# A change to a kernel

A Trainium2 kernel in raw Bass. Each change is traced through the code before it is run; then its result is given, and at the end why.

## The inputs

From the reference program:

~~~python
kernel_name = 'mk_recurrent_d2_jaxref_r8_e56ce1'
~~~

The reference program's inputs, by name, type and shape:

~~~text
L0_attn_x: float32 [4, 512, 128]
L0_attn_Wq: float32 [128, 128]
L0_attn_Wk: float32 [128, 128]
L0_attn_Wv: float32 [128, 128]
L0_attn_Wo: float32 [128, 128]
L0_attn_bo: float32 [128]
L0_attn_lambda_q1: float32 [8]
L0_attn_lambda_k1: float32 [8]
L0_attn_lambda_q2: float32 [8]
L0_attn_lambda_k2: float32 [8]
L0_attn_delta_gain: float32 [8]
L0_attn_cos_head_delta: float32 [8]
L0_attn_cos_logit_scale_raw: float32 []
L0_attn_subln_weight: float32 [16]
L0_ffn_Wqkv: float32 [384, 128]
L0_ffn_bqkv: float32 [384]
L0_ffn_Wo: float32 [128, 128]
L0_ffn_bo: float32 [128]
L0_ffn_g1: float32 [128]
L0_ffn_be1: float32 [128]
L0_ffn_g2: float32 [128]
L0_ffn_be2: float32 [128]
L0_ffn_Wg: float32 [8, 128]
L0_ffn_W1: float32 [8, 128, 512]
L0_ffn_b1: float32 [8, 512]
L0_ffn_W2: float32 [8, 512, 128]
L0_ffn_b2: float32 [8, 128]
L1_attn_in_proj_w: float32 [4, 512, 128]
L1_attn_conv_w: float32 [4, 256, 4]
L1_attn_conv_b: float32 [4, 256]
L1_attn_x_proj_w: float32 [4, 40, 256]
L1_attn_dt_proj_w: float32 [4, 256, 8]
L1_attn_dt_proj_b: float32 [4, 256]
L1_attn_A_log: float32 [4, 256, 16]
L1_attn_D: float32 [4, 256]
L1_attn_out_proj_w: float32 [4, 128, 256]
L1_ffn_router_w: float32 [8, 128]
L1_ffn_rg: float32 [8, 128, 512]
L1_ffn_ru: float32 [8, 128, 512]
L1_ffn_rd: float32 [8, 512, 128]
L1_ffn_sg: float32 [128, 1024]
L1_ffn_su: float32 [128, 1024]
L1_ffn_sd: float32 [1024, 128]
~~~

## The kernel

This version passes the check below. Parts that the changes do not touch are left out, as marked.

~~~python
import concourse.bass as bass
from concourse import mybir
from contextlib import ExitStack
fp32 = mybir.dt.float32
bf16 = mybir.dt.bfloat16
u32 = mybir.dt.uint32
ALU = mybir.AluOpType
ACT = mybir.ActivationFunctionType
AX = mybir.AxisListType
P = 128
B, N, D = 4, 512, 128
T = B * N
# ... lines 13 to 32 left out
def build_stages(nc, A, out):
    keep = ExitStack()
    with keep:
        def sb(stack, name, shape, dtype=fp32):
            return stack.enter_context(nc.sbuf_tensor(name, shape, dtype))
        XT = sb(keep, "XT", [P, B, 512])
        ident = sb(keep, "ident_sb", [P, P])
# ... lines 40 to 44 left out
        w_in = sb(keep, "w_in", [P, 512])
# ... lines 46 to 56 left out
        with keep0:
# ... lines 58 to 79 left out
            def load_part(sp, h, i, part, done):
                rows = bass.ds(h * 16 + 8 * part, 8)
                for at, src, k in ((0, 0, 3), (3, 0, 2), (5, 0, 1)):
                    sp.dma_start(qst[i][64 * part + 8 * at:64 * part + 8 * (at + k), :], qk_dram[0, src:src + k, rows, :]).then_inc(done, 16)
                for at, src, k in ((0, 0, 3), (3, 1, 2), (5, 2, 1)):
                    sp.dma_start(kst[i][64 * part + 8 * at:64 * part + 8 * (at + k), :],
                                 qk_dram[1, src:src + 1, rows, :].broadcast_to([k, 8, T])).then_inc(done, 16)
            st1 = ExitStack()
            with st1:
# ... lines 89 to 128 left out
                s_qkt, s_hi, s_r1, s_mid, s_loq, s_lok, s_qkst, s_z, s_hl = map(sem, ("qkT_in_psum", "hi_ready", "rest_ready", "mid_ready", "low_q_ready", "low_k_ready", "parts_stored", "stacks_cleared", "first_heads_loaded"))
# ... lines 130 to 133 left out
                with nc.Block() as block:
# ... lines 135 to 148 left out
                    def _(sp):
                        for b in range(B):
                            sp.dma_start(X[:, 4 * b:4 * b + 4, :], A["x"][b].rearrange("(k p) d -> p k d", p=P)).then_inc(s_x[b], 16)
                        for dst, src in first_loads:
                            sp.dma_start(dst, src).then_inc(s_w, 16)
                        for dst, src in small_loads:
                            sp.dma_start(dst, src).then_inc(s_w2, 16)
                        for dst, src in loads:
                            sp.dma_start(dst, src).then_inc(s_w3, 16)
# ... lines 158 to 165 left out
                        sp.wait_ge(s_z, 4)
# ... lines 167 to 311 left out
                    def _(pool):
# ... lines 313 to 333 left out
                        for stack in (qst[0], kst[0], qst[1], kst[1]):
                            nc.gpsimd.memset(stack[32:64, :], 0.0).then_inc(s_z, 1)
                        pool.wait_ge(s_z, 4)
# ... lines 337 to 350 left out
                    def _(act):
                        act.preload_act_table(ACT.Sqrt)
                        def keep_xnt(nb):
                            act.wait_ge(s_xnt_ps, nb + 1)
                            nc.scalar.activation(xnT[:, :].rearrange("p (b n c) -> p n b c", n=4, c=P)[:, nb, :, :],
                                                 psum[6 + nb % 2][:, :].rearrange("p (b c) -> p b c", c=P), ACT.Copy).then_inc(s_xnt, 1)
                        def keep_qkv(nb):
                            for i in range(4 * nb, 4 * nb + 4):
                                act.wait_ge(s_proj, i + 1)
                                nc.scalar.activation(qkv[:, 4 * (i % 4) + i // 4, :], psum[2 * (i % 3)][:, 0:3 * D], ACT.Copy).then_inc(s_qkv, 1)
# ... lines 361 to 365 left out
                        def high(b):
                            for n, w in enumerate("qk"):
                                act.wait_ge(s_qkt, 2 * b + n + 1)
                                nc.scalar.activation(columns(parts[w, 0], b), psum[4 + n][:, :], ACT.Copy).then_inc(s_hi, 1)
                        def middle(b):
                            for n, w in enumerate("qk"):
                                act.wait_ge(s_r1, 2 * b + n + 1)
                                nc.scalar.activation(columns(parts[w, 1], b), rest[w][:, :], ACT.Copy).then_inc(s_mid, 1)
                        def keep_ot(b):
                            act.wait_ge(s_o, 4 * b + 4)
                            nc.scalar.activation(columns(xnT, b), psum[b % 2][:, :], ACT.Copy).then_inc(s_ot, 1)
# ... lines 377 to 384 left out
                        def keep_yt(b):
                            act.wait_ge(s_yt_ps, b + 1)
                            nc.scalar.activation(columns(Y1T, b), psum[2 + b % 2][:, :], ACT.Copy).then_inc(s_yt, 1)
# ... lines 388 to 409 left out
                        nc.scalar.activation(v_tok[:, :, :], qkv[:, :, 2 * D:3 * D], ACT.Copy).then_inc(s_ach, 1)
# ... lines 411 to 533 left out
            with st2:
# ... lines 535 to 567 left out
                sem = lambda name: st2.enter_context(nc.semaphore(name))
# ... lines 569 to 583 left out
                with nc.Block() as block:
                    @block.sync
                    def _(sp):
                        for dst, src in ((starts[:, :], A["tile_starts"].partition_broadcast(P)), (blocks[:, :], A["blocks"].partition_broadcast(P)),
                                         (lane[:, :], A["lane"]), (below[:, :], A["below"])):
                            sp.dma_start(dst, src).then_inc(s_cst, 16)
# ... lines 590 to 682 left out
                    def _(pe):
# ... lines 684 to 709 left out
                        def turn_block(q, k):
# ... lines 711 to 713 left out
                            nc.tensor.transpose(bank_e[:, 0, :], xb[k % 2][:, :], ident[:, :]).then_inc(s_xt, 1)
# ... lines 715 to 778 left out
                    def _(act):
# ... lines 780 to 796 left out
                        def keep(q, u):
                            act.wait_ge(s_pvd, unit(q, u + 1))
                            act.wait_ge(s_pvt, unit(q, u))
                            nc.scalar.activation(pvs[:, :], bank_pv[:, :], ACT.Copy).then_inc(s_pvs, 1)
                        def keep_in(q, k):
                            act.wait_ge(s_xt, blk(q, k + 1))
                            nc.scalar.activation(xbT[:, :], bank_e[:, 0, :], ACT.Copy).then_inc(s_xk, 1)
                        def keep_out(q, k):
                            act.wait_ge(s_dn, blk(q, k + 1))
                            act.wait_ge(s_es[k % 2], loaded(q, k))
                            nc.scalar.activation(eo[k % 2][:, :], bank_e[:, 0, :], ACT.Copy).then_inc(s_ek, 1)
# ... lines 808 to 902 left out
            with st3:
# ... lines 904 to 922 left out
                sem = lambda name: st3.enter_context(nc.semaphore(name))
# ... lines 924 to 930 left out
                with nc.Block() as block:
# ... lines 932 to 958 left out
                    def _(act):
# ... lines 960 to 964 left out
                        def silu(b):
                            act.wait_ge(s_zz, b + 1)
                            nc.scalar.activation(part(gg, b), part(z, b), ACT.Silu).then_inc(s_gg, 1)
                        def keep_x(b):
                            act.wait_ge(s_turned, 6 + b)
                            nc.scalar.activation(XT[:, b, :], bank[4 + b][:, :, :].rearrange("p t d -> p (t d)"), ACT.Copy).then_inc(s_kept, 1)
                        act.preload_act_table(ACT.Sqrt)
                        act.wait_ge(s_turned, 1)
                        nc.scalar.activation(maskT[:, :], bank[0][:, 0, :], ACT.Copy).then_inc(s_kept, 1)
# ... lines 974 to 980 left out
                        for b in range(B):
                            act.wait_ge(s_turned, b + 2)
                            nc.scalar.activation(yT[:, 512 * b:512 * b + 512], bank[b % 2][:, :, :].rearrange("p t d -> p (t d)"), ACT.Copy, scale=sub_col[:, 0:1]).then_inc(s_kept, 1)
# ... lines 984 to 994 left out
                    def _(pe):
                        nc.tensor.transpose(bank[0][:, 0, :], mask0[:, :, :].rearrange("p t e -> p (t e)"), ident[:, :]).then_inc(s_turned, 1)
# ... lines 997 to 1084 left out
        with st4:
# ... lines 1086 to 1129 left out
            sem = lambda name: st4.enter_context(nc.semaphore(name))
# ... lines 1131 to 1141 left out
            with nc.Block() as block:
                @block.sync
                def _(sp):
                    for dst, src in ((w_r[:, :], A["w_router"]), (below[:, :], A["below"])):
                        sp.dma_start(dst, src).then_inc(s_wr, 16)
                    for dst, src in ((w_sg[:, :], A["w_sg"]), (w_su[:, :], A["w_su"]), (w_sd[:, :, :], A["w_sd"])):
                        sp.dma_start(dst, src).then_inc(s_w4, 16)
                    def load_for_taps(l):
                        sp.dma_start(w_in[:, :], A["w_in"][l:l + 1].rearrange("o p e -> p (o e)")).then_inc(s_win, 16)
# ... lines 1151 to 1194 left out
                def _(pool):
# ... lines 1196 to 1206 left out
                    for turn, l in enumerate((1, 2, 3, 0)):
# ... lines 1208 to 1210 left out
                        for tap in range(4):
                            nc.gpsimd.tensor_tensor(w_tap[:, tap, :], w_in[:, 0:256], conv_row[:, tap, :], ALU.mult).then_inc(s_wc, 1)
# ... lines 1213 to 1239 left out
                def _(pe):
                    for s in (s_gu, s_od, s_tp, s_gu8, s_ed):
                        pe.sem_inc(s, LEAD)
                    mm = nc.tensor.matmul
# ... lines 1244 to 1248 left out
                    def shared(c):
                        for f in range(8):
                            pe.wait_ge(s_hd, at(c, 8, f - 1))
                            mm(g_bank[f % 2][:, :], w_sg[:, P * f:P * f + P], XT[:, bass.ds(c, 1), :], start=True, stop=True)
                            mm(u_bank[f % 2][:, :], w_su[:, P * f:P * f + P], XT[:, bass.ds(c, 1), :], start=True, stop=True).then_inc(s_gu, 1)
# ... lines 1254 to 1264 left out
                    mm(x_bank[:, 0:P], ones[:, :], cum[0][:, 0:NT, :].rearrange("p t e -> p (t e)"), start=False, stop=True).then_inc(s_rk, 1)
# ... lines 1266 to 1277 left out
                    def experts(q, more):
                        for i in range(2):
# ... lines 1280 to 1282 left out
                            for f in range(4):
                                pe.wait_ge(s_hd8, n(4, f - 1))
                                mm(g_bank[f % 2][:, 0:CAP], w_rg[i][:, P * f:P * f + P], xgT[:, i, :], start=True, stop=True)
                                mm(u_bank[f % 2][:, 0:CAP], w_ru[i][:, P * f:P * f + P], xgT[:, i, :], start=True, stop=True).then_inc(s_gu8, 1)
# ... lines 1287 to 1302 left out
                def _(act):
# ... lines 1304 to 1308 left out
                    def shared(c):
                        for f in range(8):
                            act.wait_ge(s_gu, at(c, 8, f + 1))
                            act.wait_ge(s_hd, at(c, 8, f - 1))
                            nc.scalar.activation(sil[:, f % 2, :], g_bank[f % 2][:, :], ACT.Silu).then_inc(s_si, 1)
                        act.wait_ge(s_od, at(c, 1, 1))
                        nc.scalar.activation(GATE[:, bass.ds(c * 4, 4), :], o_bank[:, :, :], ACT.Copy).then_inc(s_oc, 1)
# ... lines 1316 to 1318 left out
                    def keep_rows(q, i):
                        act.wait_ge(s_tp, at(q, 2, i + 1))
                        act.wait_ge(s_ed, at(q, 2, i - 1))
                        nc.scalar.activation(xgT[:, i, :], x_bank[:, 0:CAP], ACT.Copy).then_inc(s_tc, 1)
                    def experts(q, more):
                        for i in range(2):
                            n = lambda per, k: at(q, 2 * per, i * per + k)
                            for f in range(4):
                                act.wait_ge(s_gu8, n(4, f + 1))
                                act.wait_ge(s_hd8, n(4, f - 1))
                                nc.scalar.activation(sil[:, f % 2, 0:CAP], g_bank[f % 2][:, 0:CAP], ACT.Silu).then_inc(s_si8, 1)
# ... lines 1330 to 1345 left out
                def _(dve):
# ... lines 1347 to 1368 left out
                    for i, src in enumerate((pr, p2)):
                        link(nc.vector.tensor_reduce(cols[:, 3 + i, :], src[:, :, :], AX.X, ALU.max))
                        link(TT(cand[:, :, :], src[:, :, :], wide(cols[:, 3 + i, :]), ALU.is_ge))
# ... lines 1372 to 1433 left out
        with st5:
            UN = 32
            DR, HR, MR, KR = 8, 8, 8, 4
            DIRECT = 3
            y_bank = [st5.enter_context(nc.psum_tensor(f"y_bank{i}", [P, 512], fp32)) for i in range(2)]
            dbx = [st5.enter_context(nc.psum_tensor(f"dbx{i}", [P, 512], fp32)) for i in range(3)]
            slots = st5.enter_context(nc.psum_tensor("slots", [P, 3, 512], fp32))
            slot = [slots[:, i, :] for i in range(3)]
            dt_dram = nc.dram_tensor("dt_turn", [2, 256, 512], fp32).ap()
            bc_dram = nc.dram_tensor("bc_turn", [2, 32, 512], fp32).ap()
            w_xp = sb(st5, "w_xp", [P, 2, 40])
            w_dt = sb(st5, "w_dt", [41, 256])
            pre_cols = sb(st5, "pre_cols", [P, 4])
            w_out = sb(st5, "w_out", [P, 2, D])
            d_all = sb(st5, "d_all", [P, 4, 2])
            d_cur = sb(st5, "d_cur", [P, 2])
# ... lines 1450 to 1459 left out
            du = sb(st5, "du", [P, 2, 2, 512])
            spread = sb(st5, "spread_sb", [P, 4, P])
            zs = sb(st5, "zs", [P, 2, 2, 512])
            dt = sb(st5, "dt", [P, 2, 512])
            duT = sb(st5, "duT", [P, 2, 4, 256])
# ... lines 1465 to 1470 left out
            sem = lambda name: st5.enter_context(nc.semaphore(name))
            s_cst, s_wpre, s_wpost, s_wz, s_zero = map(sem, ("consts5", "pre_weights", "post_weights", "z_weights", "w_dt_cleared"))
            s_xi, s_z, s_xp, s_btp, s_dtp, s_dup, s_op = map(sem, ("xi_in_psum", "z_in_psum", "xproj_in_psum", "bT_in_psum", "dt_in_psum", "duT_in_psum", "out_in_psum"))
            s_xc, s_zs, s_dbc, s_dut, s_bt, s_ab, s_ln, s_out = map(sem, ("xc_ready", "zs_ready", "dbc_ready", "duT_ready", "bT_ready", "abs_and_exp_ready", "softplus_log", "x_of_layer"))
            s_ac, s_dd = map(sem, ("a_negated_and_of_layer", "d_diag_ready"))
            s_dt, s_dtc, s_dun, s_yv = map(sem, ("dt_in_psum_ready", "dt_copied", "du_ready", "yv_ready"))
# ... lines 1477 to 1490 left out
            def wait(engine, semaphore, value):
                if not (isinstance(value, int) and value <= 0):
                    engine.wait_ge(semaphore, value)
            bank_of = [p % 3 for p in range(6)] + [0, 1] + [p % 3 for p in range(24)]
            freed_by = lambda p: max([q for q in range(p) if bank_of[q] == bank_of[p]] + [q - UN for q in range(UN) if bank_of[q] == bank_of[p]])
            first = lambda l, b: isinstance(l, int) and l == 0 and b == 0
# ... lines 1497 to 1501 left out
            for p, (k, g) in enumerate(units):
                if k == DIRECT:
                    hc_after[p] = p + 1
                elif g % 2 == 1:
                    hc_after[p] = hc_after[place[k, g - 1]] = p + 1
            with nc.Block() as block:
                @block.sync
                def _(sp):
# ... lines 1510 to 1515 left out
                    def load_z_part(l):
                        sp.dma_start(w_in[:, 256:512], A["w_in"][bass.ds(l, 1), :, 256:512].rearrange("o p e -> p (o e)")).then_inc(s_wz, 16)
# ... lines 1518 to 1529 left out
                    def spread_rows(dst, n, row, done):
                        for j in range(4):
                            sp.dma_start(dst[32 * j:32 * j + 32, :], bc_dram[n % 2, row + j:row + j + 1].broadcast_to([32, 512])).then_inc(done, 16)
# ... lines 1533 to 1539 left out
                    def spread_dt(l, n):
# ... lines 1541 to 1544 left out
                        if first(l, n - 1):
# ... lines 1546 to 1548 left out
                    def step(l, b):
                        if not first(l, b):
# ... lines 1551 to 1556 left out
                        if b == 3:
                            turn(s_z, at(l, 3, 2, 2))
# ... lines 1559 to 1566 left out
                        if b == 0 and not first(l, b):
# ... lines 1568 to 1599 left out
                def _(pool):
# ... lines 1601 to 1605 left out
                    def scale_by_b(l, n, x):
                        j, kk = x % 4, x // 4
                        if x == 0:
                            wait(pool, s_bx, at(l, n - 1, UN, last_of(2) + 1))
                            pool.wait_ge(s_bt, at(l, n, 1, 1))
                            pool.wait_ge(s_dut, at(l, n, 1, 1))
                            pool.sem_inc(s_turn, 1)
                        nc.gpsimd.tensor_scalar(scaled[:, (n + 1) % 2, kk, :, j, :], duT[:, n % 2, kk, :].rearrange("p (g c) -> p g c", c=32),
                                                BT[:, n % 2, kk, 4 + j:5 + j], 1.0, ALU.mult, ALU.mult).then_inc(s_k[1], 1)
                    def weigh(l, b, p):
                        k, g = units[p]
                        pool.wait_ge(s_sc, at(l, b, UN, p + 1))
                        if k == DIRECT:
                            wait(pool, s_fk, at(l, b, 2, g // 4))
# ... lines 1620 to 1622 left out
                        else:
                            m, q = order_in_main[k, g], place[k, g - 1]
                            if m % 4 == 1:
                                wait(pool, s_fm, at(l, b, 6, m // 4 - 1))
                            if g == 1:
                                pool.wait_ge(s_cb[k], at(l, b, 64, 64))
                            nc.gpsimd.tensor_tensor(hcm[:, (m - 1) % MR:m % MR + 1, :], hs[:, q % HR:p % HR + 1:p - q, :],
                                                    Cc[:, k:k + 1, :].broadcast_to([P, 2, 512]), ALU.mult).then_inc(s_hc, 2)
                    def step(l, b):
# ... lines 1632 to 1642 stand in the diff
                    for x in range(10, 16):
                        nc.gpsimd.tensor_scalar(scaled[:, 0, x // 4, :, x % 4, :], duT[:, 0, x // 4, :].rearrange("p (g c) -> p g c", c=32),
                                                BT[:, 0, x // 4, x % 4:x % 4 + 1], 1.0, ALU.mult, ALU.mult).then_inc(s_k[0], 1)
                    for b in range(4):
                        step(0, b)
                    for l in range(1, 4):
                        for b in range(4):
                            step(l, b)
                @block.tensor
                def _(pe):
                    mm = nc.tensor.matmul
                    def xi(l, n, h, taps, dst=slot):
                        if taps[0] == 0:
                            if h == 1:
                                if layer(l, n) == 0:
                                    pe.wait_ge(s_wc, 16)
                                else:
                                    pe.wait_ge(s_win, 128 + 16 * layer(l, n))
                                if n >= 4:
                                    pe.wait_ge(s_out, at(l, n - 4, 1, 1))
# ... lines 1663 to 1669 stand in the diff
                            last.then_inc(s_xi, 1)
                    def z(l, n, h):
                        wait(pe, s_wz, layer(l, n) * 16)
                        pe.wait_ge(s_dut, at(l, n, 1, 1))
                        if h == 1:
                            wait(pe, s_out, at(l, n, 1, -1))
                        elif not first(l, n) and more(l, n + 1):
                            pe.wait_ge(s_xc, at(l, n + 1, 2, 2))
                        e = 256 + P * h
                        mm(slot[2 * h][:, :], w_in[:, e:e + P], XT[:, n % 4, :], start=True, stop=True).then_inc(s_z, 1)
                    def x_proj(l, n, h):
                        if h == 0:
                            if not first(l, n):
                                pe.wait_ge(s_zs, at(l, n - 1, 1, 1))
                            pe.wait_ge(s_xc, at(l, n, 2, 2))
                            pe.wait_ge(s_wpre, layer(l, n) * 64 + 64)
                        last = mm(slot[2][0:40, :], w_xp[:, h, :], xc[:, n % 2, h, :], start=(h == 0), stop=(h == 1))
                        if h == 1:
                            last.then_inc(s_xp, 1)
                    def turn_b(l, n):
                        pe.wait_ge(s_dbc, at(l, n, 1, 1))
                        for kk in range(4):
                            last = nc.tensor.transpose(slot[2][:, 40 * kk:40 * kk + 40], dbc[0:40, P * kk:P * kk + P], ident[0:40, 0:40])
                        last.then_inc(s_btp, 1)
                    def dt_proj(l, n, h):
                        pe.wait_ge(s_dbc, at(l, n, 1, 1))
                        pe.wait_ge(s_gz, 1)
                        mm(slot[h][:, :], w_dt[:, P * h:P * h + P], dbc[:, :], start=True, stop=True).then_inc(s_dtp, 1)
                    def turn_du(l, n, h):
                        if h == 1:
                            pe.wait_ge(s_bt, at(l, n, 1, 1))
                            wait(pe, s_out, at(l, n - 1, 1, 0))
                        else:
                            pe.wait_ge(s_dtc, at(l, n, 1, 2))
                        pe.wait_ge(s_dun, at(l, n, 2, h + 1))
                        for kk in range(4):
                            last = nc.tensor.transpose(slot[2 * h][:, P * kk:P * kk + P], du[:, n % 2, h, P * kk:P * kk + P], ident[:, :])
                        last.then_inc(s_dup, 1)
                    def out_proj(l, b, h):
                        if h == 0:
                            if more(l, b + 2):
                                pe.wait_ge(s_bt, at(l, b, 1, 3))
                            elif b == 2:
                                pe.wait_ge(s_zs, at(l, 3, 1, 1))
                            wait(pe, s_out, at(l, b, 1, 0))
                            pe.wait_ge(s_yv, at(l, b, 2, 2))
                            pe.wait_ge(s_wpost, l * 16 + (0 if b < 0 else 16))
                        last = mm(slot[2][:, :], w_out[:, h, :], zs[:, b % 2, h, :], start=(h == 0), stop=(h == 1))
                        if h == 1:
                            last.then_inc(s_op, 1)
                    def input_of(l, b, p):
# ... lines 1721 to 1726 left out
                        if first(l, b) and p == 0:
                            pe.wait_ge(s_dcp, 8)
                        wait(pe, s_sc, at(l, b, UN, freed_by(p) + 1))
                        if k == DIRECT:
                            mm(dbx[bank_of[p]][:, :], spread[:, g % 4, :], du[:, b % 2, g // 4, :], start=True, stop=True).then_inc(s_bx, 1)
                        else:
                            for kk in range(4):
                                last = nc.tensor.transpose(dbx[bank_of[p]][:, P * kk:P * kk + P], scaled[:, (b + k) % 2, kk, g, :, :].rearrange("p j c -> p (j c)"), ident[:, :])
                            last.then_inc(s_bx, 1)
                    def start_y(l, b, h):
                        if h == 0:
                            pe.wait_ge(s_dd, l * 2 + 2)
                        wait(pe, s_yv, at(l, b, 2, h - 1))
                        for q in range(4):
                            c = slice(32 * q, 32 * q + 32)
                            last = mm(y_bank[h][c, :], d_diag[:, h, c], xc[:, b % 2, h, :], start=True, stop=False, tile_position=(0, 32 * q), skip_group_check=True)
                        last.then_inc(s_ys, 1)
                    def fold_quad(l, b, k, h):
                        pe.wait_ge(s_hc, at(l, b, UN, weighed(k, 4 * h + 3)))
                        for q in range(4):
                            g = 4 * h + q
                            src = hck[:, g % KR, :] if k == DIRECT else hcm[:, order_in_main[k, g] % MR, :]
                            last = mm(y_bank[h][32 * q:32 * q + 32, :], fold[:, :], src, start=False, stop=((k, h) in ((DIRECT - 1, 0), (DIRECT, 1))), tile_position=(0, 32 * q), skip_group_check=True)
                        last.then_inc(s_fk if k == DIRECT else s_fm, 1)
                    def step(l, b):
                        n = b + 1
                        for v in range(UN):
                            if v == 0 and not first(l, b):
                                z(l, b, 0)
                            input_of(l, b, v)
                            if first(l, b) and v == 2:
                                xi(0, 1, 0, (2, 3), y_bank)
                                for h in (1, 0):
                                    z(0, 0, h)
                            late = 2 if first(l, b) else 0
                            if more(l, n):
                                if v - late in (1, 2):
                                    x_proj(l, n, v - late - 1)
                                if v == (5 if late else 4):
# ... lines 1766 to 1780 stand in the diff
                                if v == 7:
# ... lines 1782 to 1791 stand in the diff
                                fold_quad(l, b, 0, 1)
                            if v == 19:
                                fold_quad(l, b, DIRECT, 0)
                            if v == 20:
# ... lines 1796 to 1799 left out
                    for h in (1, 0):
                        xi(0, 0, h, every)
# ... lines 1802 to 1806 left out
                    xi(0, 1, 1, every, y_bank)
                    xi(0, 1, 0, (0, 1), y_bank)
                    for h in range(2):
                        turn_du(0, 0, h)
                    pe.wait_ge(s_cst, 64)
                    for g in range(8):
                        pe.wait_ge(s_dtc, g // 4 + 1)
                        wait(pe, s_dcp, g - 2)
                        mm(dbx[g % 3][:, :], spread[:, g % 4, :], dt[:, g // 4, :], start=True, stop=True).then_inc(s_dsp, 1)
# ... lines 1816 to 1819 left out
                            step(l, b)
                    fold_quad(3, 3, 2, 0)
                    fold_quad(3, 3, 2, 1)
                    fold_quad(3, 3, DIRECT, 1)
                    for h in range(2):
                        out_proj(3, 3, h)
                @block.scalar
                def _(act):
                    def silu_xi(l, n, src=slot):
                        act.wait_ge(s_wpre, layer(l, n) * 64 + 64)
                        wait(act, s_ys, at(l, n - 1, 2, 0))
                        for h in (1, 0):
                            act.wait_ge(s_xi, at(l, n, 2, 2 - h))
                            nc.scalar.activation(xc[:, n % 2, h, :], src[h][:, :], ACT.Silu, bias=pre_cols[:, h:h + 1]).then_inc(s_xc, 1)
                    def silu_z(l, b):
                        wait(act, s_op, at(l, b, 1, -1))
                        act.wait_ge(s_z, at(l, b, 2, 2))
                        nc.scalar.activation(zs[:, b % 2, :, :], slots[:, 0:3:2, :], ACT.Silu).then_inc(s_zs, 1)
                    def copy_dbc(l, n):
                        wait(act, s_bst, at(l, n, 16, 0))
                        act.wait_ge(s_gz, 1)
                        act.wait_ge(s_xp, at(l, n, 1, 1))
                        nc.scalar.activation(dbc[0:40, :], slot[2][0:40, :], ACT.Copy).then_inc(s_dbc, 1)
                    def copy_dut(l, n):
                        wait(act, s_k[1], at(l, n - 1, 16, 0))
                        act.wait_ge(s_dup, at(l, n, 2, 2))
                        nc.scalar.activation(duT[:, n % 2, :, :].rearrange("p k (h c) -> p h k c", c=P), slots[:, 0:3:2, :].rearrange("p h (k c) -> p h k c", c=P), ACT.Copy).then_inc(s_dut, 1)
                    def copy_bt(l, n):
                        wait(act, s_k[1], at(l, n - 1, 16, 0))
                        act.wait_ge(s_btp, at(l, n, 1, 1))
                        nc.scalar.activation(BT[:, n % 2, :, :], slot[2][:, 0:160].rearrange("p (k c) -> p k c", c=40)[:, :, 8:24], ACT.Copy).then_inc(s_bt, 1)
                    def abs_dt(l, n):
                        wait(act, s_dst, at(l, n - 1, 16, 0))
                        act.wait_ge(s_dtp, at(l, n, 2, 2))
                        nc.scalar.activation(dt[:, :, :], slots[:, 0:2, :], ACT.Abs).then_inc(s_ab, 1)
                    def copy_dt(l, n):
                        act.wait_ge(s_dun, at(l, n, 2, 2))
                        nc.scalar.activation(dt[:, :, :], slots[:, 0:2, :], ACT.Copy).then_inc(s_dtc, 1)
                    def copy_first_dt(h):
                        act.wait_ge(s_dun, h + 1)
                        nc.scalar.activation(dt[:, h, :], slot[h][:, :], ACT.Copy).then_inc(s_dtc, 1)
# ... lines 1861 to 1866 left out
                    def copy_out(l, b):
                        act.wait_ge(s_op, at(l, b, 1, 1))
                        nc.scalar.activation(XT[:, b % 4, :], slot[2][:, :], ACT.Copy).then_inc(s_out, 1)
                    def scale_by_b(l, n, k, x):
                        j, kk = x % 4, x // 4
                        if x == 0:
                            if k == 0:
                                wait(act, s_bx, at(l, n - 1, UN, last_of(1) + 1))
                                act.wait_ge(s_bt, at(l, n, 1, 1))
                                act.wait_ge(s_dut, at(l, n, 1, 1))
                            else:
                                act.wait_ge(s_bx, at(l, n, UN, last_of(0) + 1))
                        nc.scalar.activation(scaled[:, (n + k) % 2, kk, :, j, :], duT[:, n % 2, kk, :].rearrange("p (g c) -> p g c", c=32),
                                             ACT.Copy, scale=BT[:, n % 2, kk, 4 * k + j:4 * k + j + 1]).then_inc(s_k[k], 1)
                    def d_of_layer(l):
                        wait(act, s_ys, at(l, 0, 2, 0))
                        nc.scalar.activation(d_cur[:, :], d_all[:, bass.ds(l, 1), :].rearrange("p l h -> p (l h)"), ACT.Copy).then_inc(s_ac, 1)
                        act.wait_ge(s_ac, l * 2 + 4)
                        for h in range(2):
                            nc.scalar.activation(d_diag[:, h, :], ident[:, :], ACT.Copy, scale=d_cur[:, h:h + 1]).then_inc(s_dd, 1)
                    def a_of_layer(l):
                        wait(act, s_dec, at(l, 0, UN, 0))
                        nc.scalar.activation(a_cur[:, :], a_all[:, bass.ds(l, 1), :].rearrange("p l u -> p (l u)"), ACT.Copy).then_inc(s_ac, 1)
                        act.wait_ge(s_ac, l * 2 + 3)
                    def decay(l, b, p):
                        k, g = units[p]
                        if first(l, b):
                            act.wait_ge(s_dcp, g + 1)
                        elif p == 0:
                            act.wait_ge(s_dtr[b % 2], by_parity(l, b, 64) - 64 * (1 - b % 2))
                        wait(act, s_sc, at(l, b, UN, p - DR + 1))
                        nc.scalar.activation(dec[:, p % DR, :], dtr[:, b % 2, g, :], ACT.Exp, scale=a_cur[:, 4 * g + k:4 * g + k + 1]).then_inc(s_dec, 1)
                    def step(l, b):
                        n = b + 1
                        if b == 0 and not first(l, b):
                            a_of_layer(l)
                        for w in range(UN):
                            decay(l, b, w)
                            if w == 0 and not first(l, b):
                                if more(l, n):
                                    silu_xi(l, n)
                                silu_z(l, b)
                                act.preload_act_table_set("natural_log_exp_and_others")
                            if w == 5 and first(l, b):
                                silu_xi(0, 1, y_bank)
# ... lines 1912 to 1915 left out
                            if more(l, n):
                                if w == (6 if first(l, b) else 3):
                                    copy_dbc(l, n)
                                if w == (7 if first(l, b) else 5):
# ... lines 1920 to 1930 left out
                                if 22 <= w < 30:
                                    for x in (2 * (w - 22), 2 * (w - 22) + 1):
                                        scale_by_b(l, n, 0, x)
                            if w == 18 and not first(l, b):
                                copy_out(l, b - 1)
                            if w in last_scales:
                                for x in last_scales[w]:
                                    scale_by_b(l, b, 2, x)
                    last_scales = {12: (0, 1), 13: (2, 3), 14: (4, 5), 16: (6, 7), 17: (8, 9), 19: (10, 11, 12), 20: (13, 14, 15)}
                    silu_xi(0, 0)
# ... lines 1941 to 1952 left out
                    nc.scalar.activation(flat, flat, ACT.Copy, scale=-1.0).then_inc(s_ac, 1)
# ... lines 1954 to 1956 left out
                    for x in range(10):
                        scale_by_b(0, 0, 0, x)
# ... lines 1959 to 1965 left out
                def _(dve):
                    nc.vector.memset(dbc[32:41, :], 1.0).then_inc(s_gz, 1)
                    TT = nc.vector.tensor_tensor
                    def make_dt(l, n, h):
                        if h == 0:
                            dve.wait_ge(s_ln, at(l, n, 1, 1))
                        nc.vector.scalar_tensor_tensor(slot[h][:, :], slot[h][:, :], 0.0, dt[:, h, :], ALU.max, ALU.add).then_inc(s_dt, 1)
                    def make_du(l, n, h):
                        if h == 0:
                            wait(dve, s_bx, at(l, n - 1, UN, 0))
                        dve.wait_ge(s_dt, at(l, n, 2, h + 1))
                        dve.wait_ge(s_xc, at(l, n, 2, 2))
                        TT(du[:, n % 2, h, :], slot[h][:, :], xc[:, n % 2, h, :], ALU.mult).then_inc(s_dun, 1)
                    def gate_y(l, b, h):
                        if h == 0:
                            dve.wait_ge(s_fm, at(l, b, 6, 6))
                            dve.wait_ge(s_fk, at(l, b, 2, 2))
                            dve.wait_ge(s_zs, at(l, b, 1, 1))
                        TT(zs[:, b % 2, h, :], y_bank[h][:, :], zs[:, b % 2, h, :], ALU.mult).then_inc(s_yv, 1)
# ... lines 1985 to 1995 left out
                    def scan(l, b, p):
# ... lines 1997 to 2002 left out
                        wait(dve, s_hc, at(l, b, UN, hc_after[p - HR] if p >= HR else hc_after[p - HR + UN] - UN))
                        nc.vector.tensor_tensor_scan(hs[:, p % HR, :], dec[:, p % DR, :], dbx[bank_of[p]][:, :], 0.0, ALU.mult, ALU.add).then_inc(s_sc, 1)
                    def step(l, b):
                        n = b + 1
                        for u in range(UN):
# ... lines 2008 to 2014 stand in the diff
                                make_dt(l, n, u - 9)
                                make_du(l, n, u - 9)
                    for h in range(2):
                        make_dt(0, 0, h)
# ... lines 2019 to 2033 left out
        with st6:
            X = sb(st6, "X6", [P, NT, D])
            bank = [st6.enter_context(nc.psum_tensor(f"s6_bank{i}", [P, 4, D], fp32)) for i in range(4)]
            sem = lambda name: st6.enter_context(nc.semaphore(name))
            s_g6 = sem("gate_ready")
            s_t6, s_r6, s_o6 = map(sem, ("s_by_token", "x_steps", "x_transfers"))
            with nc.Block() as block:
                @block.tensor
                def _(pe):
                    for b in range(B):
                        for t in range(4):
                            last = nc.tensor.transpose(bank[b][:, t, :], XT[:, b, P * t:P * t + P], ident[:, :])
                        last.then_inc(s_t6, 1)
                @block.scalar
                def _(act):
                    nc.scalar.activation(GATE[:, :, :], GATE[:, :, :], ACT.Silu).then_inc(s_g6, 1)
# ... lines 2050 to 2067 left out
def laid_out(i):
# ... lines 2069 to 2076 left out
    a = {
# ... lines 2078 to 2088 left out
        "ident": np.eye(128, dtype=np.float32),
        "w_in": wrap(t2(f("L1_attn_in_proj_w"))),
# ... lines 2091 to 2115 left out
~~~

## The check

Each version is built for the chip and then run in the instruction-level simulator with its race detector on. The run must end, and the outputs must be finite and agree with the reference within bounds. A version can fail by a data race, a semaphore race, a deadlock, NaN or inf, wrong values, a read of memory that it has not written, or a refusal by the build. The simulator fills memory that was never written with NaN and refuses most reads of bytes that still belong to an earlier tile. The race detector takes semaphore waits and drains, with what follows from them, as order. Queue order serves between TensorE's matmuls and transposes, except in the row-tile case below; on another engine it does not order a compute instruction's write after an earlier compute instruction's read, whatever the distance. It also counts as data races, when nothing orders them, two engines on one PSUM bank and 32-partition quadrant, reads included; two matmuls from different row tiles of one tiling mode into one bank and quadrant; and two Pool instructions in which different Q7 cores both read or both write the same 16 partitions, the cores being counted from each operand's start partition. A wait on an engine's compute instruction covers its earlier compute instructions. Most reads of SBUF or PSUM bytes last written under another tensor's name are refused, padding included.

## Change 1, to the kernel above

~~~diff
--- before.py
+++ after.py
@@ -1632,11 +1632,14 @@
                         for p in range(UN):
                             if units[p][0] == DIRECT or units[p][1] % 2 == 1:
                                 weigh(l, b, p)
-                            if p < 4:
-                                for x in range(4 * p, 4 * p + 4) if first(l, b) else (8 + 2 * p, 9 + 2 * p):
+                            if p < 4 and first(l, b):
+                                for x in range(4 * p, 4 * p + 4):
+                                    scale_by_b(l, b, x)
+                            if p < 2 and not first(l, b):
+                                for x in ((11, 12, 13), (14, 15))[p]:
                                     scale_by_b(l, b, x)
                             if p >= 28 and more(l, b + 1):
-                                for x in (2 * (p - 28), 2 * (p - 28) + 1):
+                                for x in ((0, 1), (2, 3, 4), (5, 6, 7), (8, 9, 10))[p - 28]:
                                     scale_by_b(l, b + 1, x)
                     pool.wait_ge(s_bt, 1)
                     pool.wait_ge(s_dut, 1)
@@ -1663,7 +1666,9 @@
                                 else:
                                     wait(pe, s_out, at(l, n, 1, 1) - 4)
                                 if dst is slot:
-                                    wait(pe, s_dut, at(l, n, 1, 0))
+                                    wait(pe, s_dtc, at(l, n - 1, 1, 2))
+                            elif dst is slot:
+                                wait(pe, s_dut, at(l, n, 1, 0))
                         for d in taps:
                             last = mm(dst[h][:, d:512], w_tap[:, 3 - d, P * h:P * h + P], XT[:, n % 4, 0:512 - d], start=(d == 0), stop=(d == 3))
                         if taps[-1] == 3:
@@ -1766,15 +1771,15 @@
                                     turn_b(l, n)
                                 if v - late // 2 in (5, 6):
                                     dt_proj(l, n, v - late // 2 - 5)
-                                if v in (17, 18):
-                                    turn_du(l, n, v - 17)
+                                if v in (15, 17):
+                                    turn_du(l, n, (v - 15) // 2)
                                 if v == 30:
                                     z(l, n, 1)
                             if more(l, n + 1):
-                                if v in (21, 22, 23, 24):
-                                    xi(l, n + 1, 1, (v - 21,))
-                                if v in (25, 27, 28, 29):
-                                    xi(l, n + 1, 0, ((25, 27, 28, 29).index(v),))
+                                if v in (14, 18, 21, 22):
+                                    xi(l, n + 1, 1, ((14, 18, 21, 22).index(v),))
+                                if v in (24, 25, 28, 29):
+                                    xi(l, n + 1, 0, ((24, 25, 28, 29).index(v),))
                             if not first(l, b):
                                 if v == 0:
                                     fold_quad(l, b - 1, 2, 0)
@@ -1782,10 +1787,10 @@
                                     fold_quad(l, b - 1, 2, 1)
                                 if v == 8:
                                     fold_quad(l, b - 1, DIRECT, 1)
-                                if v in (14, 15):
-                                    out_proj(l, b - 1, v - 14)
-                            if v in (10, 12):
-                                start_y(l, b, (v - 10) // 2)
+                                if v in (11, 12):
+                                    out_proj(l, b - 1, v - 11)
+                            if v in (9, 10):
+                                start_y(l, b, v - 9)
                             if v == 13:
                                 fold_quad(l, b, 0, 0)
                             if v == 16:
@@ -2008,7 +2013,7 @@
                             if u % 4 == 3:
                                 times_b(l, b, u // 4)
                             scan(l, b, u)
-                            if u == 8 and not first(l, b):
+                            if u == 7 and not first(l, b):
                                 for h in range(2):
                                     gate_y(l, b - 1, h)
                             if u in (9, 10) and more(l, n):
~~~

### Trace

**Step 1. The hunks, in order.**
- Pool `step`: redistributes `scale_by_b` calls. The head of a later step does x 11..15, and p 28..31 does x 0..10. Touches `scaled`, `duT`, `BT`, `s_k[1]`.
- PE `xi`: for `h == 1` into `slot`, the wait changes from `s_dut, at(l, n, 1, 0)` to `s_dtc, at(l, n - 1, 1, 2)`. For `h == 0` into `slot`, the `s_dut` wait is new.
- PE `step`: `turn_du` moves from v 17, 18 to 15, 17. `xi` h=1 moves to 14, 18, 21, 22, and h=0 to 24, 25, 28, 29. These are PSUM `slot[0..2]`.
- PE `step`: `out_proj` moves to v 11, 12 (`slot[2]`), and `start_y` to v 9, 10 (`y_bank`).
- DVE `step`: `gate_y` moves from u 8 to u 7.

**Step 2. Pool coverage.** In a later step the tail does (0,1), (2,3,4), (5,6,7), (8,9,10), which is x 0..10. The next head does (11,12,13), (14,15). Together that is x 0..15 once each and in order. In the first step, p 0..3 covers 0..15. So `s_k[1]` still gets 16 increments per chunk. x 0 still issues at p 28 with its waits on `s_bx`, `s_bt` and `s_dut`. The later x follow on Pool behind those waits. No count is disturbed.

**Step 3. Gate at u 7.** `gate_y(l, b-1, h)` waits for `s_fk, at(l, b-1, 2, 2)`, which `fold_quad(l, b - 1, DIRECT, 1)` raises at PE v 8. Can PE get to v 8 when DVE has only finished scans 0..7? `bank_of` begins 0,1,2,0,1,2,0,1,0, so place 8 uses bank 0, last held by place 6. `freed_by(8)` is 6, so `input_of(8)` needs 7 scans of this step, and DVE has issued 8. The fold also needs `s_hc` from Pool's previous step, whose last `weigh` is at p 31 with only earlier-step inputs. There is no cycle here.

**Step 4. `start_y` and `out_proj`.** `start_y` h=0 at v 9 waits `s_yv, at(l, b, 2, -1)`, the first gate of step b-1. h=1 at v 10 waits for the second gate. Both gates issue at u 7 after v 8, so the `y_bank` reads precede the overwrites. `input_of(9)` needs place 7 freed (bank 1), which is 8 scans, available before the gate. `input_of(10)` uses bank 2, last held by place 5. `out_proj` h=0 at v 11 waits `s_bt` of chunk n (`at(l, b-1, 1, 3)` equals `at(l, n, 1, 1)`), which frees `slot[2]` from `turn_b`. It also waits `s_yv` for both gates. `input_of(11)` uses bank 0, held by place 8, and needs 9 scans, which DVE issues after the gates. Closed by those waits.

**Step 5. `turn_du` at 15 and 17.** h=0 writes `slot[0]` behind `s_dtc, at(l, n, 1, 2)`, the end of `copy_dt`. h=1 writes `slot[2]` behind `s_out, at(l, n - 1, 1, 0)`, raised by `copy_out(l, b - 1)` on ACT at w 18. Can ACT reach w 18 while PE stands at v 17? `decay` 18 needs 11 scans, and PE has already fed place 17. The visible lines form no cycle. ACT's exact placement of `copy_dt` and `copy_dut` is in left-out lines.

**Step 6. Steady-state `xi`.** At v 14, `xi(l, n+1, 1, (0,))` writes `slot[1]`. Its wait becomes `s_dtc, at(l, n_step, 1, 2)`. `copy_dt(l, n)` reads `slots[:, 0:2, :]` after `s_dun`, hence after `make_du`. Two increments come from `copy_first_dt`, and one from each later chunk, so chunk 1 yields 3, which is `at(0, 1, 1, 2)`. That covers `slot[1]`. At v 24, h=0 waits `s_dut` of the step's chunk, and `copy_dut` is the last reader of `slot[0]`. The `elif` stands level with `if h == 1:`, so h=0 does reach it. Taps on h=1 spread from 14 to 22, and nothing else writes `slot[1]` between. Sound in steady state.

**Step 7. The prologue `xi`.** The same function is called by `for h in (1, 0): xi(0, 0, h, every)` with the default `dst=slot`. What does the new wait ask there? From uses such as `turn_du(0, 0, h)` waiting `s_dtc, at(l, n, 1, 2)` for two first copies and step 6's value of 3, `at(l, n, per, k)` is (4l + n)·per + k. With l = 0 and n = 0, the new argument is `at(0, -1, 1, 2)` = -1 + 2 = 1. The helper `wait` drops only values that are `<= 0`, so PE really executes `wait_ge(s_dtc, 1)`. The old argument was `at(0, 0, 1, 0)` = 0 and was dropped.

**Step 8. Who raises `s_dtc` to 1?** `copy_first_dt(0)` does, after `s_dun` reaches 1. `make_du(0, 0, 0)` raises `s_dun` after `dve.wait_ge(s_xc, at(l, n, 2, 2))`, which is 2. `s_xc` is raised by `silu_xi(0, 0)`, which waits `s_xi` at 1 and 2. `s_xi` is raised only by the last tap of `xi`, which on PE stands behind the new wait. `make_du` also needs `s_dt`, fed through `dt_proj(0, 0, h)` on the same blocked PE queue. The cycle is PE → ACT → DVE → ACT → PE.

**Step 9. Can anything break the cycle?** Could a hidden pre-increment supply the 1? PE's later `pe.wait_ge(s_dtc, g // 4 + 1)` uses 1 to mean that `dt[:, 0, :]` is copied and 2 for `dt[:, 1, :]`, which leaves no lead. `copy_dt` needs `s_dun` of at least 4, later still. Could `every` not begin at 0? `xi(0, 1, 1, every, y_bank)` must start its bank with `d == 0`, and `last.then_inc` needs tap 3, so `every` covers all four. The definition of `at` is left out, but every printed use fits the linear form.

**Step 10. Weighing.** The steady-state moves hold by their waits. The prologue call, reached at the beginning of stage 5 on every schedule, makes PE wait for a semaphore whose first increment depends on that PE instruction. No race or wrong value in stage 5's main loop would be met before it. The forecast is a hang.

Verdict before the run: it deadlocks (chance of passing: 4 in 100).

### Result

The version deadlocked.

~~~text
DeadlockException: Deadlock detected!
simulate(): machine quiescent with 41 timeline(s) still parked — deadlock:
  core 0 I-12309: parked on SemWait { wait: SyncWait { sync_type: semaphore, id: 204, ant_name: Some("xi_in_psum"), wait_mode: sem_ge_imm, wait_value: Some(1), wait_reg: None }, receive_overhead_ns: 8 }
  core 0 I-14466: parked on SemWait { wait: SyncWait { sync_type: semaphore, id: 217, ant_name: Some("softplus_log"), wait_mode: sem_ge_imm, wait_value: Some(1), wait_reg: None }, receive_overhead_ns: 7 }
  core 0 I-6376: parked on SemWait { wait: SyncWait { sync_type: semaphore, id: 213, ant_name: Some("dbc_ready"), wait_mode: sem_ge_imm, wait_value: Some(1), wait_reg: None }, receive_overhead_ns: 0 }
  core 0 I-7125: parked on SemWait { wait: SyncWait { sync_type: semaphore, id: 215, ant_name: Some("bT_ready"), wait_mode: sem_ge_imm, wait_value: Some(1), wait_reg: None }, receive_overhead_ns: 8 }
  core 0 I-8377: parked on SemWait { wait: SyncWait { sync_type: semaphore, id: 222, ant_name: Some("dt_copied"), wait_mode: sem_ge_imm, wait_value: Some(1), wait_reg: None }, receive_overhead_ns: 29 }
[cut]
~~~

## Why change 1 failed

Another version passed the same check. Against the failing version (the hunks that bear on the fault; 7 others are left out):

~~~diff
--- before.py
+++ after.py
@@ -1665,9 +1666,9 @@
                                     pe.wait_ge(s_out, at(l, n - 4, 1, 1))
                                 else:
                                     wait(pe, s_out, at(l, n, 1, 1) - 4)
-                                if dst is slot:
+                                if dst is x_slot and not first(l, n):
                                     wait(pe, s_dtc, at(l, n - 1, 1, 2))
-                            elif dst is slot:
+                            elif dst is x_slot:
                                 wait(pe, s_dut, at(l, n, 1, 0))
                         for d in taps:
                             last = mm(dst[h][:, d:512], w_tap[:, 3 - d, P * h:P * h + P], XT[:, n % 4, 0:512 - d], start=(d == 0), stop=(d == 3))
~~~

Change 1 makes `xi` with `h == 1` into `slot` execute `wait(pe, s_dtc, at(l, n - 1, 1, 2))`. The prologue calls `xi(0, 0, h, every)` with the default `dst`, so the value is at(0, -1, 1, 2) = -1 + 2 = 1. The helper drops only values `<= 0`, so the wait is real; the old `s_dut` value was 0 and was dropped.

The first `s_dtc` increment comes from `copy_first_dt(0)`, which waits for `s_dun`. `make_du` waits for `s_xc` at 2, `silu_xi(0, 0)` for `s_xi`, and `s_xi` is raised by the `xi` matmuls behind the new wait. The parked waits on "xi_in_psum", "dbc_ready", "bT_ready" and "softplus_log" at 1 fit this. I-8377 on "dt_copied" at 1 is likely the PE wait; the message names no engine.

The deciding rule is from the code: a wait must not require an increment that depends on work behind it in the same queue. In the repair, `and not first(l, n)` drops the wait at chunk 0, where no earlier chunk needs protection, and keeps it for later chunks whose `dst` is `x_slot`. The name `x_slot` replaces `slot` there and its definition is not printed, but the guard removes the chunk 0 wait whatever it is. That is a cure. The cycle consists of the kernel's own semaphore waits, so a chip would hang too (not run).

The trace in hindsight. The forecast was right. Step 7 decided it by computing 1 for the prologue wait, and step 8 closed the cycle. Recounted: `freed_by(8)` is 6, so 7 scans; chunk 1 brings `s_dtc` to 3, equal to at(0, 1, 1, 2); `copy_dt(0, 1)` needs `s_dun` at 4. The parked "softplus_log" wait suggests DVE had not got past `make_dt`, ahead of the `s_xc` wait in step 8; that step named the dependency through `dt_proj` as well. Step 3's claim about Pool's last `weigh` rests on the order of `units`, which is left out, and step 5 on the left-out placement of `copy_dt` and `copy_dut`. Step 9 inferred `at` from its uses. The result confirms the hang but settles none of the steady-state doubts, since stage 5 stopped in its prologue.

To carry over. When a wait in a shared helper is retargeted to another semaphore or an earlier chunk, evaluate its value for the first prologue call, check whether the drop-if-nonpositive guard still removes it, and trace whether the first increment depends on the instruction being held.
